# A change to a kernel

A Trainium2 kernel in raw Bass. Each change is traced through the code before it is run; then its result is given, and at the end why.

## The inputs

The reference program's inputs, by name, type and shape:

~~~text
x: float32 [4, 750, 128]
L0_tok_Wl: float32 [124, 128]
L0_tok_bl: float32 [124]
L0_tok_bias: float32 [128]
L0_tok_Wc: float32 [512, 128, 31]
L0_tok_bc: float32 [512]
L0_tok_W2: float32 [128, 512]
L0_tok_b2: float32 [128]
L0_attn_W_qkv: float32 [128, 192]
L0_attn_W_out: float32 [64, 128]
L0_attn_b_out: float32 [128]
L0_ffn_Wa: float32 [3, 160, 160]
L0_ffn_ba: float32 [3, 160]
L0_ffn_Ws: float32 [3, 160, 160]
L0_ffn_bs: float32 [3, 160]
L1_attn_k: float32 [8, 128, 60, 60]
L1_attn_v: float32 [8, 128, 60, 60]
L1_attn_w_qkvs: float32 [128, 128]
L1_attn_fc_w: float32 [128, 128]
L1_attn_fc_b: float32 [128]
L1_attn_gamma: float32 [128]
L1_attn_beta: float32 [128]
L1_ffn_router_w: float32 [64, 128]
L1_ffn_bias: float32 [64]
L1_ffn_shared_w_gate: float32 [2, 64, 128]
L1_ffn_shared_w_up: float32 [2, 64, 128]
L1_ffn_shared_w_down: float32 [2, 128, 64]
L1_ffn_w_gate: float32 [64, 64, 128]
L1_ffn_w_up: float32 [64, 64, 128]
L1_ffn_w_down: float32 [64, 128, 64]
~~~

## The kernel

This version passes the check below. Parts that the changes do not touch are left out, as marked.

~~~python
from contextlib import ExitStack, contextmanager
import numpy as np
import concourse.bass as bass
from concourse import mybir
F32 = mybir.dt.float32
F16 = mybir.dt.float16
ALU = mybir.AluOpType
ACT = mybir.ActivationFunctionType
AX = mybir.AxisListType.X
B, T_IN, C = 4, 750, 128
HEADS, TAPS = 4, 31
HID = 512
MC = HID // 128
T = T_IN - TAPS + 1
P = 120
R = T // P
HALF = T // 2
# ... lines 18 to 24 left out
KEYS = 7200
KW = 128
KT = KEYS // KW
TAIL = KEYS - KT * KW
CH = 4 * KW
NCH = KEYS // CH
TILES = KT + 1
# ... lines 32 to 34 left out
CAP = int(B * T * TOPK * 2.0 / E)
# ... lines 36 to 38 left out
NMC = B * T // MT
# ... lines 40 to 68 left out
QUARTERS = 3 * MC * 4
def max_steps(b):
    first = [at for at in range(QUARTERS) if at % 12 in (1, 2, 3, 5, 6, 9, 10)]
    if b == B - 2:
        return list(zip(first, range(len(first))))
# ... lines 74 to 76 left out
    return list(zip(times, range(len(first), R * NCH + 1)))
def max_slot(n):
    last = dict((k, at) for at, k in max_steps(B - 1))
# ... lines 80 to 82 left out
def side_steps(b):
# ... lines 84 to 87 left out
    if b == B - 1:
        steps.append((QUARTERS - 1, (MAX, 0, "shift", 0)))
    for row, (first, last) in ((mix, MIX_SPAN), (down + attn, ATTN_SPAN)):
        times = [LONG.get(x[2:], 1) for x in row]
        steps += [(first + sum(times[:n]) * (last - first) // sum(times), x) for n, x in enumerate(row)]
# ... lines 93 to 148 left out
for row, at in ((0, 11), (1, 16), (2, 21), (3, 26)):
    SOLO_STEPS += [("pe", "score", row, at), ("dve", "score", row, at + 1), ("act", "score", row, at + 2),
                   ("pe", "turn", row, at + 2), ("act", "turn", row, at + 3), ("pe", "weigh", row, at + 3),
                   ("dve", "weigh", row, at + 4)]
for row, at in ((4, 31), (5, 38)):
    SOLO_STEPS += [("pe", "early", row, at), ("act", "early", row, at + 1), ("pe", "score", row, at + 1),
                   ("dve", "score", row, at + 2), ("act", "score", row, at + 3), ("pe", "front", row, at + 3),
                   ("act", "front", row, at + 4), ("pe", "turn", row, at + 4), ("act", "turn", row, at + 5),
                   ("pe", "weigh", row, at + 5), ("dve", "weigh", row, at + 6)]
# ... lines 158 to 162 left out
def beside(b, engine=None, tile=None, pair=None):
# ... lines 164 to 166 left out
        last = n + 1 == B
# ... lines 168 to 170 left out
    return [x for n, e, t, i, x in steps if (b is None or n == b) and e == engine
            and (tile is None or t == tile) and (pair is None or i == pair)]
# ... lines 173 to 180 left out
class Order:
    def __init__(self, eng, sem):
        self.eng, self.sem, self.base, self.n = eng, sem, 0, 0
    def link(self, ins):
        ins.then_inc(self.sem, 1)
        self.n += 1
        self.eng.wait_ge(self.sem, self.base + self.n)
    @contextmanager
    def loop(self, first, end, per):
        before = self.base + self.n - first * per
        with self.eng.Fori(first, end) as i:
            self.base, self.n = before + i * per, 0
            yield i
            assert self.n == per, f"the body links {self.n} times, not {per}"
        self.base, self.n = before + end * per, 0
class Region:
    def __init__(self, tensor, words):
        self.tensor, self.words, self.at = tensor, words, 0
    def take(self, *shape, dtype=F32):
        n = int(np.prod(shape))
        words = n if dtype == F32 else (n + 1) // 2
        assert self.at + words <= self.words, (self.at + words, self.words)
        piece = self.tensor[:, self.at:self.at + words]
        self.at += words
        if dtype != F32:
            piece = piece.bitcast(dtype)[:, 0:n]
        if len(shape) == 2:
            piece = piece.rearrange("p (a b) -> p a b", a=shape[0])
# ... lines 209 to 214 stand in the diff
        def sb(name, shape, dt=F32):
            return ctx.enter_context(nc.sbuf_tensor(name, shape, dt))
        def sem(name):
            return ctx.enter_context(nc.semaphore(name))
        ps = ctx.enter_context(nc.psum_tensor("ps", [128, 8, 512], F32))
        h = sb("h", [P, B * R, C])
        xres = sb("xres", [P, B * R, C])
        gates = sb("gates", [128, B * T], F16)
        ident = sb("ident", [128, 128])
        ones = sb("ones", [128, 128])
        ones16 = sb("ones16", [128, 128], F16)
        causal = sb("causal", [P, P])
        before = sb("before", [P, P], F16)
        bc_sb = sb("bc_sb", [128, MC])
# ... lines 229 to 234 stand in the diff
        m0 = sb("m0", [128, 128])
        g1 = sb("g1", [128, 128])
        m1 = sb("m1", [128, 128])
        zrow = sb("zrow", [1, 512], F16)
        carry = sb("carry", [P, E])
        stats = sb("stats", [P, R, 6])
        mv = sb("mv", [P, R, 2])
        rstd = sb("rstd", [P, R])
        vare = sb("vare", [P, R])
        power = sb("power", [P, R])
        nbias = sb("nbias", [P, R])
        zero6 = sb("zero6", [P, R])
        mx0 = sb("mx0", [P, R, CHUNKS])
        shift0 = sb("shift0", [P, R, P], F16)
        eps = sb("eps", [P, R])
        idle = sb("idle", [P, 1])
        warm = sb("warm", [128, 1])
        mx2 = sb("mx2", [P, 2])
        nm = sb("nm", [P, R])
        sums = sb("sums", [P, R, 2])
        den = sb("den", [P, R])
        rden = sb("rden", [P, R])
        VT = 144
        KSET = 14952
        REGION_C = 9136
        region_k = Region(sb("region_k", [128, 2 * KSET]), 2 * KSET)
        wc = [[region_k.take(MC, n, 128, dtype=F16) for _ in range(2)] for n in (EV, OD, EV)]
        ys = [[[region_k.take(XP, dtype=F16) for _ in range(2)] for _ in range(3)] for _ in range(2)]
        zz_at = region_k.at
        zz = region_k.take(MC, T)
        k_hi, k_lo, v_hi, v_lo = [], [], [], []
        for n in range(2):
            region_k.at = n * KSET
            k_hi.append(region_k.take(KEYS, dtype=F16))
            k_lo.append(region_k.take(KEYS, dtype=F16))
            v_hi.append(region_k.take(TILES, VT, dtype=F16))
            v_lo.append(region_k.take(TILES, C, dtype=F16))
        region_k.at = 0
        wg_hi, wg_lo, wu_hi, wu_lo, wd_hi, wd_lo = (region_k.take(NSEQ * 128, dtype=F16) for _ in range(6))
        assert region_k.at <= KSET
        region_b = Region(sb("region_b", [128, B * T]), B * T)
        q_hi = region_b.take(B, T, dtype=F16)
        q_lo = region_b.take(B, T, dtype=F16)
        region_b.at = 0
        wc_s = [region_b.take(8, 128) for _ in range(2)]
        x_hi = q_hi.rearrange("p b t -> p (b t)")
        x_lo = q_lo.rearrange("p b t -> p (b t)")
# ... lines 282 to 294 left out
        yT = region_c.take(T)
        qg = region_c.take(T)
        v0 = region_c.take(R, C)[0:P]
        pr = region_c.take(T)[0:P]
        prT = region_c.take(T)[0:P]
# ... lines 300 to 303 left out
        p_hi = [region_c.take(T, dtype=F16) for _ in range(2)]
        p_lo = [region_c.take(T, dtype=F16) for _ in range(2)]
# ... lines 306 to 335 left out
        k16 = region_c.take(CH, dtype=F16)
# ... lines 337 to 341 left out
        vt = [region_c.take(2, CH, dtype=F16) for _ in range(2)]
        vt_tail = region_c.take(2, KW, dtype=F16)
# ... lines 344 to 346 left out
        region_c.at = 2 * T
        xnT = region_c.take(T)
# ... lines 349 to 353 left out
        msk = region_c.take(R, E, dtype=F16)[0:P]
        y0 = region_c.take(R, C)[0:P]
        gate2 = y0[:, :, 0:E]
        gate_t = region_c.take(T)[0:E]
        router_end = region_c.at
        shift = [region_c.take(R, P, dtype=F16)[0:P] for _ in range(2)]
        mxk = region_c.take(R, CHUNKS)[0:P]
        assert region_c.at <= keys_at
        region_c.at = 3 * T
        xn_l = region_c.take(R, C)[0:P]
        v0_l = region_c.take(R, C)[0:P]
        pr_l = region_c.take(T)[0:P]
        assert region_c.at <= router_end
        prT_l = xn_l.rearrange("p r c -> p (r c)")[:, 0:T]
        yT_l, qg_l = (gates32[:, n * T:(n + 1) * T] for n in range(2))
        region_c.at = 0
        ac = [region_c.take(MT) for _ in range(SETS)]
        assert region_c.at <= 2 * T
        region_k.at = KSET
        out_cm = region_k.take(MT)
        sg = [region_k.take(MT) for _ in range(SETS)]
        a_hi = [region_k.take(MT, dtype=F16) for _ in range(SETS)]
        a_lo = [region_k.take(MT, dtype=F16) for _ in range(SETS)]
        fin = region_k.take(MT // P, C)[0:P]
        gt = [gates32[:, n * MT:(n + 1) * MT] for n in range(SETS)]
        gates_dram = nc.dram_tensor("gates_dram", [E, B * T], F32).ap()
        band_dram = nc.dram_tensor("band_dram", [WT, NW, HEADS * WIN], F32).ap()
        names = """mix_in const_in ones_ready warm_done gated_ready dve_own pool_own wprod_ps wprod_sb zero_ready zero_out
            x_in shifted exp_done w_ready ysum_ready y_hi_done y_ready
            shared_full act_read dve_read wc_hi_ready wc_lo_ready wc_sum wc_sum_hi wc_ready
# ... lines 384 to 390 stand in the diff
        s = {n: sem(n) for n in names}
        s_written = [sem(f"band_written{u}") for u in range(2)]
        s_wc = [sem(f"wc_in{u}") for u in range(2)]
        s_band = [sem(f"band_in{u}") for u in range(NBAND)]
        s_kf = [sem(f"kf_in{u}") for u in range(2)]
        s_vf = [sem(f"vf_in{u}") for u in range(2)]
        s_wf = [sem(f"wf_in{u}") for u in range(2)]
        s_tail = sem("tail_in")
        s_gt = [sem(f"gates_in{u}") for u in range(SETS)]
        s_vt = [sem(f"v_turned{u}") for u in range(2)]
        s_vt_tail = sem("v_tail_turned")
        def bank(n, parts=128):
# ... lines 403 to 408 stand in the diff
            return bass.AP(tensor=band_dram.tensor, offset=i * ROW,
                           ap=[[NW * ROW + 1, WT], [WIN, GW * HEADS], [1, TAPS]])
        def taps_of(n):
            piece = wc_f[n % 2].rearrange("p (t c) -> p t c", c=128)
            return piece[:, 0:8], piece[:, 8:16]
        def product_bank(b, m, p):
            return (MC * b + m + p) % 2
        def attn_banks(b):
            return 4
        def band_buffer(b, j):
            if b == 0:
                return (j + 2) % NBAND, j // NBAND + 1
            return j % 2, 1 + NW // 2 * (b - 1) + j // 2 + 1
        def post_bank(b):
            return 5 if b + 1 < B else 7
        def shared(b, what, k, kind=MIX):
            return SHARED[kind, b, what, k][:2]
        mix_loads = [(wl_sb, "WlT"), (mask, "mask"), (ident, "ident"), (tokb, "tok_bias")]
        const_loads = [
            (wq_sb, "WqT"), (wk_sb, "WkT"), (wv_sb, "WvT"), (wo_sb, "Wo"),
            (w1_sb, "W1"), (fc_sb, "fcT"), (bc_sb, "bc"), (w2_sb, "W2T"), (causal, "causal"),
            (before, "before"), (rw_sb, "rwT"), (rb_sb, "rb"),
        ]
        row_loads = ["b2", "bo", "fcb", "gamma", "beta"]
        MIX_IN = 16 * (len(mix_loads) + 1)
        CONST_IN = 16 * (len(const_loads) + len(row_loads))
        block = ctx.enter_context(nc.Block())
        @block.sync
        def _(sp):
# ... lines 438 to 470 left out
            def turn_tail(b):
                sp.wait_ge(s["v_split"], DONE[b, "tail"])
                sp.dma_start_transpose(v_hi[b % 2][:, KT:KT + 1, 0:C], vt_tail[:, 0]).then_inc(s_vt_tail, 16)
                sp.dma_start_transpose(v_lo[b % 2][:, KT:KT + 1, :], vt_tail[:, 1]).then_inc(s_vt_tail, 16)
# ... lines 475 to 484 left out
            for b, c in ITEMS:
                if c == "tail":
# ... lines 487 to 489 left out
                    sp.dma_start(kf_tail, d["k"][b, :, KT * KW:]).then_inc(s_tail, 16)
                    sp.dma_start(vf_tail, d["v"][b, :, KT * KW:]).then_inc(s_tail, 16)
                    continue
                n = TURN[b, c]
                u, at = n % 2, slice(c * CH, (c + 1) * CH)
# ... lines 495 to 509 left out
            sp.wait_ge(s["acc_ps"], B - 1)
            for n in range(3 * NWP):
                if n >= 2:
                    sp.wait_ge(s["wf_done"], n - 1)
# ... lines 514 to 525 left out
            for c in range(NMC):
                sp.wait_ge(s["gates_out"], 16 * ((c * MT + MT - 1) // T + 1))
# ... lines 528 to 536 left out
        def _(pool):
# ... lines 538 to 547 left out
            g.memset(ones16[:], 1.0)
# ... lines 549 to 601 left out
            def split_tail(b):
                kh, kl = k_hi[b % 2], k_lo[b % 2]
                if b == 1:
                    pool.wait_ge(s["prod_full"], 3 * MC * B)
                if b >= 2:
                    pool.wait_ge(s["acc_ps"], b - 1)
                pool.wait_ge(s_tail, 32 * (b + 1))
                own.link(g.tensor_copy(kh[:, KT * KW:], kf_tail))
                g.tensor_tensor(kl[:, KT * KW:], kf_tail, kh[:, KT * KW:], ALU.subtract
# ... lines 611 to 616 left out
            def split(b, c):
                kh, kl = k_hi[b % 2], k_lo[b % 2]
                n = TURN[b, c]
                u, at = n % 2, slice(c * CH, (c + 1) * CH)
# ... lines 621 to 627 left out
                own.link(g.tensor_copy(kh[:, at], kf[u]))
                g.tensor_tensor(kl[:, at], kf[u], kh[:, at], ALU.subtract).then_inc(s["klo_ready"], 1)
# ... lines 630 to 654 left out
            pool.wait_ge(s["acc_ps"], B - 1)
            for n in range(3 * NWP):
                part = slice((n % NWP) * (NSEQ * 128 // NWP), (n % NWP + 1) * (NSEQ * 128 // NWP))
# ... lines 658 to 661 left out
                g.tensor_tensor(lo[:, part], wf[n % 2], hi[:, part], ALU.subtract).then_inc(s["wf_done"], 1)
# ... lines 663 to 671 left out
        def _(act):
# ... lines 673 to 680 left out
            def mix(b, what, k):
# ... lines 682 to 688 left out
                elif what == "band":
                    turn, bk = shared(b, what, k)
                    act.wait_ge(s["shared_full"], turn)
                    a.activation(bandT[k % 2 * (b == 0)], bank(bk, WIN)[:, 0:HEADS * WT], ACT.Copy
                                 ).then_inc(s["act_read"], 1)
                elif what == "split":
                    act.wait_ge(s["ysum_ready"], b + 1)
                    y = ytmp.rearrange("p (n two) -> p n two", two=2)
                    for n, src in enumerate((y[:, :, 0], y[:, :, 1], xsum)):
                        a.activation(ys[b % 2][n][0], src, ACT.Copy).then_inc(s["y_hi_done"], 1)
                elif what == "high":
# ... lines 700 to 702 left out
                    a.activation(wc[0][0][:, k // 2, at:at + 8], e, ACT.Copy, scale=W_SCALE)
                    n = 8 - k % 2
                    a.activation(wc[1][0][:, k // 2, at:at + n], o[:, 0:n], ACT.Copy, scale=W_SCALE
                                 ).then_inc(s["wc_hi_ready"], 1)
                elif what == "sums":
                    act.wait_ge(s["wc_sum"], k + 1)
                    a.activation(wc[2][0][:, k // 2, 8 * (k % 2):8 * (k % 2) + 8], wc_s[k % 2], ACT.Copy, scale=W_SCALE
# ... lines 710 to 717 left out
            def attn(b, what, k):
# ... lines 719 to 721 left out
                elif (what, k) in PAIR_S and what != "value":
# ... lines 723 to 730 left out
                    else:
                        act.wait_ge(s["s_full"], NS * b + PAIR_S[what, k])
                        last = a.activation(halves(yT), two(bk), ACT.Copy)
                    last.then_inc(s["s_free"], 1)
                elif (what, k) == ("query", 0):
                    act.wait_ge(s["t_full"], NT * b + PAIR_T[what, k])
                    a.activation(halves(qg), two(bk + 2), ACT.Copy).then_inc(s["t_free"], 1)
                elif (what, k) == ("query", 1):
                    act.wait_ge(s["t_full"], NT * b + PAIR_T[what, k])
                    a.activation(halves(q_hi[:, b, :]), two(bk + 2), ACT.Copy).then_inc(s["q_hi_done"], 1)
                elif what == "turn":
                    act.wait_ge(s["t_full"], NT * b + PAIR_T[what, k])
                    last = a.activation(prT[:, 0:min(k + 1, 3) * P], bank(bk + 2, P)[:, 0:min(k + 1, 3) * P], ACT.Copy)
                    if k >= 3:
                        last = a.activation(prT[:, HALF:(k + 1) * P], bank(bk + 3, P)[:, 0:(k - 2) * P], ACT.Copy)
                    last.then_inc(s["t_free"], 1)
            def product_done(b, m, p):
                if p:
                    act.wait_ge(s["zneg_ready"], 2 * (MC * b + m) + p)
                    a.activation(zn, zn, ACT.Exp).then_inc(s["zexp_done"], 1)
            for what, k in MIX_ALONE:
                mix(0, what, k)
            def weight_products():
                act.wait_ge(s["wprod_ps"], 1)
                for n, (dst, scale) in enumerate(((g0, 64 ** -0.5), (m0, 1.0), (g1, C ** -0.5), (m1, 1.0))):
                    last = a.activation(dst[:], bank(6)[:, 128 * n:128 * (n + 1)], ACT.Copy, scale=scale)
                last.then_inc(s["wprod_sb"], 1)
            for b in range(B):
                for m, p, quarter, early, steps in layer_order(b):
                    if (b, m, p, quarter) == (0, 1, 0, 0):
                        weight_products()
                    if quarter == 3:
                        product_done(b, m, p)
                    for kind, at, what, k in steps:
                        if kind == MIX:
                            mix(at, what, k)
                        if kind == ATTN:
                            attn(at, what, k)
            def exponentials(b, t, u, parts=KW):
                act.wait_ge(s["st_ps"], TILES * b + t + 1)
                if not isinstance(t, int) or t > 1:
                    act.wait_ge(s["pv_done"], TILES * b + t - 1)
                elif b:
# ... lines 774 to 780 stand in the diff
                half = slice(k * HALF, (k + 1) * HALF)
                n1 = min(k + 1, 4) * P if k < 4 else HALF
                if what == "norm":
                    normalise(xn_l, h[:, b * R:(b + 1) * R, :], 3 * b + 1, range(3 * k, 3 * k + 3))
                    return
                if what == "score":
                    act.wait_ge(s["nmax_ready"], R * b + k + 1)
                    if k < 4:
                        last = a.activation(pr_l[:, 0:n1], bank(5, P)[:, 0:n1], ACT.Exp, bias=nm[:, k:k + 1],
                                            accum_out=sums[:, k, 0:1])
                    else:
                        a.activation(pr_l[:, 0:HALF], pr_l[:, 0:HALF], ACT.Exp, bias=nm[:, k:k + 1],
                                     accum_out=sums[:, k, 0:1])
                        last = a.activation(pr_l[:, HALF:(k + 1) * P], bank(5, P)[:, 0:(k - 2) * P], ACT.Exp,
                                            bias=nm[:, k:k + 1], accum_out=sums[:, k, 1:2])
                    last.then_inc(s["post_free"], 1)
                    return
                act.wait_ge(s["post_full"], USE[SOLO, b, what, k])
                if what == "x":
                    last = a.activation(yT_l[:, half], bank(5)[:, 0:HALF], ACT.Copy)
                elif what == "query":
                    last = a.activation(qg_l[:, half], bank(5)[:, 0:HALF], ACT.Copy)
                elif what == "value":
                    last = a.activation(v0_l[:, 3 * k:3 * k + 3, :].rearrange("p r c -> p (r c)"),
                                        bank(5, P)[:, 0:3 * C], ACT.Copy)
                elif what == "early":
                    last = a.activation(pr_l[:, 0:HALF], bank(5, P)[:, 0:HALF], ACT.Copy)
                elif what == "front":
                    last = a.activation(prT_l[:, 0:HALF], bank(5, P)[:, 0:HALF], ACT.Copy)
                elif k < 4:
                    last = a.activation(prT_l[:, 0:n1], bank(5, P)[:, 0:n1], ACT.Copy)
                else:
                    last = a.activation(prT_l[:, HALF:(k + 1) * P], bank(5, P)[:, 0:(k - 2) * P], ACT.Copy)
                last.then_inc(s["post_free"], 1)
            def end(b, what, k):
                half = slice(k * HALF, (k + 1) * HALF)
# ... lines 817 to 821 left out
                if what == "x":
                    a.activation(xnT[:, half], bank(5)[:, 0:HALF], ACT.Copy).then_inc(s["post_free"], 1)
                else:
                    a.activation(q_hi[:, b, half], bank(5)[:, 0:HALF], ACT.Copy).then_inc(s["q_hi_done"], 1)
            def post(b, what, k):
                bk = post_bank(b)
                half = slice(k * HALF, (k + 1) * HALF)
# ... lines 829 to 831 left out
                elif what == "turn":
                    act.wait_ge(s["post_full"], USE[POST, b, what, k])
                    a.activation(xnT[:, half], bank(bk)[:, 0:HALF], ACT.Copy).then_inc(s["post_free"], 1)
                elif what == "x":
                    act.wait_ge(s["post_full"], USE[POST, b, what, k])
                    a.activation(xnT[:, half], bank(bk)[:, 0:HALF], ACT.Copy)
                    a.activation(q_hi[:, b, half], bank(bk)[:, 0:HALF], ACT.Copy).then_inc(s["post_free"], 1)
# ... lines 839 to 841 left out
                elif what == "gates":
# ... lines 843 to 845 left out
                    a.activation(gate_t[:, half], bank(bk, E)[:, 0:HALF], ACT.Copy).then_inc(s["gate_turned"], 1)
                    act.wait_ge(s["gate_turned"], 2 * b + k + 1)
                    act.sem_inc(s["post_free"], 1)
                    if k == 1:
                        act.dma_start(gates_dram[:, b * T:(b + 1) * T], gate_t).then_inc(s["gates_out"], 16)
            for b in range(B):
                exponentials(b, 0, 0)
                exponentials(b, 1, 1)
                def eight(i, ts=range(8)):
                    for t in ts:
                        exponentials(b, 8 * i + t, t % 2)
                        if isinstance(i, int):
# ... lines 858 to 862 left out
                exponentials(b, KT, 0, TAIL)
                for x in beside(b, "act", KT):
                    step(*x)
                act.wait_ge(s["rden_ready"], b + 1)
                for r in range(3, R):
                    o = (r - 3) * (C + 1)
                    last = a.activation(y0[:, r, :], ps[0:P, 7, o:o + C], ACT.Copy, scale=rden[:, r:r + 1])
                last.then_inc(s["acc_free"], 1)
# ... lines 871 to 874 left out
            def high_part(n, u):
                act.wait_ge(s["a_ready"], n + 1)
                act.wait_ge(s["down_done"], n + 1)
                a.activation(a_hi[u], ac[u], ACT.Copy).then_inc(s["a_hi_ready"], 1)
            def chunk_done(c):
# ... lines 880 to 882 left out
                a.activation(out_cm, bank(sum_bank(c))[:, 0:MT], ACT.Copy, scale=1 / (A_SCALE * X_SCALE)
# ... lines 884 to 896 left out
        def _(dve):
# ... lines 898 to 900 left out
            def mix(b, what, k):
# ... lines 902 to 941 left out
                elif what == "low":
                    dve.wait_ge(s["wc_hi_ready"], k + 1)
                    e, o = taps_of(k)
                    for p, src in enumerate((e, o[:, 0:8 - k % 2])):
                        at = slice(8 * (k % 2), 8 * (k % 2) + src.shape[1])
# ... lines 947 to 952 left out
                elif what == "sums":
                    dve.wait_ge(s["wc_sum_hi"], k + 1)
                    at = slice(8 * (k % 2), 8 * (k % 2) + 8)
# ... lines 956 to 996 left out
            def statistics(src, n, parts=range(3)):
                for part in parts:
# ... lines 999 to 1011 left out
            def attn(b, what, k):
# ... lines 1013 to 1046 left out
                elif (what, k) == ("query", 1):
                    dve.wait_ge(s["q_hi_done"], b + 1)
                    own.link(v.tensor_tensor(halves(q_lo[:, b, :]), two(bk + 2), halves(q_hi[:, b, :]), ALU.subtract))
                    dve.sem_inc(s["t_free"], 1)
                    dve.sem_inc(s["q_done"], 1)
            def shifts(b):
# ... lines 1053 to 1055 left out
                for r in range(R):
                    last = v.tensor_scalar((shift[b % 2] if b else shift0)[:, r, :], ident[0:P, 0:P], nm[:, r:r + 1],
                                           None, ALU.mult)
                last.then_inc(s["shift_ready"], 1)
# ... lines 1060 to 1063 left out
                                    ).then_inc(s["first_free"], 1)
                    dve.wait_ge(s["first_free"], n + 1)
                    return
                dst = mx0[:, n % R, n // R + 1:n // R + 2]
                v.tensor_reduce(dst, bank(max_slot(n), P), AX, ALU.max).then_inc(s["first_free"], 1)
            for what, k in MIX_ALONE:
                mix(0, what, k)
            for b in range(B):
                if b == 0:
                    dve.wait_ge(s["const_in"], CONST_IN)
                for m, p, quarter, early, steps in layer_order(b):
                    for n in early[:1]:
                        first_maximum(n)
                    if quarter == 3:
                        product_done(b, m, p)
                    for n in early[1:]:
                        first_maximum(n)
                    for kind, at, what, k in steps:
                        if kind == MIX:
                            mix(at, what, k)
                        if kind == ATTN:
                            attn(at, what, k)
                        if kind == DOWN:
                            down(at, k)
                        if what == "shift":
                            shifts(0)
            for k in range(2):
                down(B - 1, k)
            def low_part(b, t, u, parts=KW):
# ... lines 1093 to 1098 stand in the diff
            def prepare(b, c, part):
                maximum_of(b, c, (0, 2, 3, 5)[part])
            def prepare_second(b, c, part):
                if part % 2 == 0:
                    maximum_of(b, c, (1, None, 4)[part])
            def prepare_tail(b):
                dve.wait_ge(s["mx_ps"], MAXIMA * (b - 1) + 1)
                v.tensor_reduce(mxk[:, :, 0], bank(4, P)[:, 0:R * TAIL].rearrange("p (r k) -> p r k", r=R),
                                AX, ALU.max).then_inc(s["mx_free"], 1)
            def step(kind, b, what, k):
                {SOLO: solo, END: end, POST: post}[kind](b, what, k)
            def solo(b, what, k):
                x = h[:, b * R:(b + 1) * R, :]
                if what == "stats":
                    statistics(x, 3 * b + 1, (k,))
                elif what == "score":
                    dve.wait_ge(s["post_full"], USE[SOLO, b, what, k])
                    n1 = (k + 1 if k < 4 else k - 2) * P
                    diag = bank(5, P)[:, n1 - P:n1]
                    own.link(v.tensor_tensor(diag, diag, causal[:], ALU.add))
                    last = v.tensor_reduce(mx2[:, 0:1], bank(5, P)[:, 0:n1], AX, ALU.max)
                    if k >= 4:
                        dve.wait_ge(s["post_free"], USE[SOLO, b, "early", k])
                        last = v.tensor_reduce(mx2[:, 1:2], pr_l[:, 0:HALF], AX, ALU.max)
                    own.link(last)
                    own.link(v.tensor_reduce(nm[:, k:k + 1], mx2[:, 0:1 + k // 4], AX, ALU.max, negate=True))
                    dve.sem_inc(s["nmax_ready"], 1)
                else:
                    dve.wait_ge(s["post_full"], USE[SOLO, b, what, k])
# ... lines 1128 to 1132 left out
            def end(b, what, k):
# ... lines 1134 to 1142 left out
                else:
                    half = slice(k * HALF, (k + 1) * HALF)
                    dve.wait_ge(s["q_hi_done"], b + k + 1)
                    own.link(v.tensor_tensor(q_lo[:, b, half], bank(5)[:, 0:HALF], q_hi[:, b, half], ALU.subtract))
                    dve.sem_inc(s["post_free"], 1)
                    dve.sem_inc(s["q_done"], 1)
            def post(b, what, k):
# ... lines 1150 to 1169 left out
                elif what == "low":
                    half = slice(k * HALF, (k + 1) * HALF)
                    dve.wait_ge(s["post_free"], USE[POST, b, "x", k])
                    own.link(v.tensor_tensor(q_lo[:, b, half], xnT[:, half], q_hi[:, b, half], ALU.subtract))
# ... lines 1174 to 1221 left out
            for b in range(B):
                if b + 1 < B:
                    prepare_tail(b + 1)
                def eight(i):
                    for t in range(8):
# ... lines 1227 to 1229 left out
                        if isinstance(i, int):
# ... lines 1231 to 1236 left out
                low_part(b, KT, 0, TAIL)
                if b + 1 < B:
                    shifts(b + 1)
                for x in beside(b, "dve", KT):
                    step(*x)
                dve.wait_ge(s["acc_ps"], b + 1)
# ... lines 1243 to 1245 left out
                dve.sem_inc(s["rden_ready"], 1)
# ... lines 1247 to 1249 left out
                last.then_inc(s["acc_free"], 1)
# ... lines 1251 to 1288 left out
        def _(pe):
# ... lines 1290 to 1314 left out
            def down(b, k):
# ... lines 1316 to 1318 left out
                for r in range(3):
                    t = (3 * k + r) * P
                    for m in range(MC):
                        last = mm(bank(bk, P)[:, r * C:(r + 1) * C], zz[:, m, t:t + P], w2_sb[:, m, :],
# ... lines 1323 to 1369 left out
            def first_maximum(n):
# ... lines 1371 to 1374 left out
                if left is not None:
# ... lines 1376 to 1378 left out
                q, keys = q_hi[:, 0, n % R * P:(n % R + 1) * P], k16[n // R % 2]
                if n == R * NCH:
                    for r in range(R):
                        last = mm(bank(3, P)[:, r * TAIL:(r + 1) * TAIL], q_hi[:, 0, r * P:(r + 1) * P],
# ... lines 1383 to 1386 left out
            def conv(b, m, p, quarter, early):
# ... lines 1388 to 1402 left out
                for j in range(4 * quarter, min(4 * quarter + 4, n)):
                    if j % 4 == 2:
                        for row in early[:1]:
                            first_maximum(row)
# ... lines 1407 to 1411 left out
                for row in early[1:]:
                    first_maximum(row)
# ... lines 1414 to 1423 left out
            for b in range(B):
                for m, p, quarter, early, steps in layer_order(b):
                    conv(b, m, p, quarter, early)
# ... lines 1427 to 1439 left out
            def solo(b, what, k):
                half = slice(k * HALF, (k + 1) * HALF)
# ... lines 1442 to 1455 left out
                elif what in ("early", "score"):
                    at = slice(0, HALF) if what == "early" else slice(HALF if k >= 4 else 0, (k + 1) * P)
                    last = mm(bank(5, P)[:, 0:at.stop - at.start], qg_l[:, k * P:(k + 1) * P], yT_l[:, at],
                              start=True, stop=True)
                elif what in ("front", "turn"):
                    first = 3 if what == "turn" and k >= 4 else 0
                    for t in range(first, 3 if what == "front" else k + 1):
                        last = nc.tensor.transpose(bank(5, P)[:, (t - first) * P:(t - first + 1) * P],
# ... lines 1464 to 1469 left out
            def end(b, what, k):
                half = slice(k * HALF, (k + 1) * HALF)
# ... lines 1472 to 1482 left out
            def post(b, what, k):
# ... lines 1484 to 1487 left out
                if what == "turn":
                    pe.wait_ge(s["acc_free"], 2 * (b + 1))
# ... lines 1490 to 1506 left out
                elif what == "place":
                    pe.wait_ge(s["msk_ready"], b + 1)
                    for r in range(R + 1):
                        o = bank(bk, P)[:, r * E:(r + 1) * E]
                        for t in range(min(r + 1, R)):
                            w = before if t == r else ones16[0:P, 0:P]
                            last = mm(o, w[:] if t == r else w, msk[:, t, :], start=(t == 0),
                                      stop=(t == min(r, R - 1)))
                elif what == "gates":
                    pe.wait_ge(s["gates_ready"], b + 1)
                    for r in range(3):
                        last = nc.tensor.transpose(bank(bk, E)[:, r * P:(r + 1) * P], gate2[:, 3 * k + r, :],
                                                   ident[0:P, 0:P])
                last.then_inc(s["post_full"], 1)
            def maximum_of(b, c2, u, r):
                c = 2 * c2 + u
                pe.wait_ge(s["klo_ready"], 2 + DONE[b, c])
                pe.wait_ge(s["mx_free"], MAXIMA * (b - 1) + 2 + R * c + r)
                mm(bank(4, P), q_hi[:, b, r * P:(r + 1) * P], k_hi[b % 2][:, c * CH:(c + 1) * CH],
                   start=True, stop=True).then_inc(s["mx_ps"], 1)
            def prepare_tail(b):
                pe.wait_ge(s["klo_ready"], 2 + DONE[b, "tail"])
                pe.wait_ge(s["mx_free"], MAXIMA * (b - 1) + 1)
                for r in range(R):
                    last = mm(bank(4, P)[:, r * TAIL:(r + 1) * TAIL], q_hi[:, b, r * P:(r + 1) * P],
                              k_hi[b % 2][:, KT * KW:], start=True, stop=True)
                last.then_inc(s["mx_ps"], 1)
            def key_scores(b, t, u, parts=KW, row=None):
                first = isinstance(t, int) and t < 2
                if b or not first:
                    pe.wait_ge(s["lo_ready"], TILES * b + (0 if first else t - 1))
                if b == 0 and t % 4 == 0:
# ... lines 1539 to 1560 stand in the diff
                vl = v_lo[b % 2][0:parts, at, :].rearrange("p a c -> p (a c)")
                def sums(r, n=C + 1):
                    o = (r % 3) * (C + 1)
                    return ps[0:P, 6 + r // 3, o:o + n]
                if b == 0 and t == KT:
                    pe.wait_ge(s_vt_tail, 32)
                elif b == 0 and t % 4 == 0:
                    n = TURN[b, t // 4]
                    pe.wait_ge(s_vt[n % 2], 32 * (n // 2 + 1))
                if b == 0 and t == 0:
                    pe.wait_ge(s["ones_columns"], 1)
                pe.wait_ge(s["p_hi_ready"], TILES * b + t + 1)
                for r in range(R):
                    ph = p_hi[u][0:parts, r * P:(r + 1) * P]
                    mm(sums(r), ph, vh, start=False, stop=False, skip_group_check=True)
                    mm(sums(r, C), ph, vl, start=False, stop=False, skip_group_check=True)
                if row is not None:
                    maximum_of(b + 1, *row)
                pe.wait_ge(s["lo_ready"], TILES * b + t + 1)
                for r in range(R):
                    last = mm(sums(r), p_lo[u][0:parts, r * P:(r + 1) * P], vh, start=False, stop=False,
                              skip_group_check=True)
                last.then_inc(s["pv_done"], 1)
            def zero_sums(start):
                for w in range(2):
                    last = mm(bank(6 + w, P)[:, 0:3 * (C + 1)], ones16[0:1, 0:P], zrow[:, 0:3 * (C + 1)],
                              start=start, stop=not start, skip_group_check=True)
                return last
            pe.wait_ge(s["s_free"], NS * (B - 1))
            pe.wait_ge(s["t_free"], NT * (B - 1))
            pe.wait_ge(s["q_done"], B - 1)
            for b in range(B):
                if b:
                    pe.wait_ge(s["klo_ready"], 2 + DONE[b, NCH - 1])
                    for n in (TURN[b, NCH - 2], TURN[b, NCH - 1]):
                        pe.wait_ge(s_vt[n % 2], 32 * (n // 2 + 1))
                    pe.wait_ge(s_vt_tail, 32 * (b + 1))
                    pe.wait_ge(s["ones_columns"], 2)
                else:
                    pe.wait_ge(s["prod_free"], 3 * MC * B)
                key_scores(b, 0, 0)
                if b:
                    pe.wait_ge(s["acc_free"], 2 * b)
                zero_sums(True)
                if b == 0:
                    pe.wait_ge(s["first_free"], R * NCH + 1)
                    for k in range(2):
                        down(B - 1, k)
                    pe.wait_ge(s["prod_free"], 3 * MC * B)
# ... lines 1610 to 1617 stand in the diff
                        first, second, third = (((i, u, 3 * (t // 2 % 2) + k) if b + 1 < B else None) for k in range(3))
                        early = first if t % 2 == 0 else None
                        if last and t == 7:
# ... lines 1621 to 1626 stand in the diff
                        if isinstance(i, int):
                            for x in beside(b, "pe", 8 * i + t):
                                step(*x)
                for i in range(EIGHTS):
                    eight(i, i == LAST)
                weigh(b, KT, 0, TAIL)
                zero_sums(False).then_inc(s["acc_ps"], 1)
            def up(n):
                c, sq, u = n // NSEQ, n % NSEQ, n % SETS
                at = bass.ds(c * MT, MT)
                xh, xl = x_hi[:, at], x_lo[:, at]
                pe.wait_ge(s["up_free"], n + 1)
                for k, (wh, wl) in enumerate(((wg_hi, wg_lo), (wu_hi, wu_lo))):
                    o = bank(2 * u + k)[:, 0:MT]
                    mm(o, wh[:, bass.ds(sq * 128, 128)], xh, start=True, stop=False)
                    mm(o, wh[:, bass.ds(sq * 128, 128)], xl, start=False, stop=False)
                    last = mm(o, wl[:, bass.ds(sq * 128, 128)], xh, start=False, stop=True)
                    if k == 0:
                        last.then_inc(s["gate_ps"], 1)
                last.then_inc(s["up_ps"], 1)
            def down(n):
                sq, u, c = n % NSEQ, n % SETS, n // NSEQ
                pe.wait_ge(s["a_lo_ready"], n + 1)
                o = bank(sum_bank(c))[:, 0:MT]
                mm(o, wd_hi[:, bass.ds(sq * C, C)], a_hi[u], start=(sq == 0), stop=False)
                mm(o, wd_hi[:, bass.ds(sq * C, C)], a_lo[u], start=False, stop=False)
                mm(o, wd_lo[:, bass.ds(sq * C, C)], a_hi[u], start=False, stop=(sq == PAIRS)
                   ).then_inc(s["down_done"], 1)
            def chunk_done(c):
# ... lines 1656 to 1660 left out
            pe.wait_ge(s["wf_done"], 3 * NWP)
# ... lines 1662 to 1666 left out
            for n in range(ALLP):
# ... lines 1668 to 1678 left out
                if n == 0:
                    pe.wait_ge(s["acc_free"], 2 * B)
# ... lines 1681 to 1695 left out
def _laid_out(i):
# ... lines 1697 to 1701 left out
    d = {
        "xT": f([xp[b, LEFT:LEFT + TP].T for b in range(B)]),
        "xw": f([xp[b, WT * j:WT * j + WIN] for b in range(B) for j in range(NW)]),
        "WlT": f(np.asarray(i["L0_tok_Wl"]).T),
# ... lines 1706 to 1708 left out
        "bc": f(np.asarray(i["L0_tok_bc"]).reshape(MC, 128).T),
        "W2T": f(np.asarray(i["L0_tok_W2"]).T.reshape(MC, 128, C).transpose(1, 0, 2)),
# ... lines 1711 to 1716 left out
        "fcT": f(np.asarray(i["L1_attn_fc_w"]).T),
# ... lines 1718 to 1720 left out
        "rwT": f(np.asarray(i["L1_ffn_router_w"]).T),
# ... lines 1722 to 1724 left out
    for n, name in enumerate(("WqT", "WkT", "WvT")):
        d[name] = f(qkv[:, 64 * n:64 * (n + 1)].T)
    def pieces(w):
        return w.reshape(128, NWP, NSEQ * 128 // NWP).transpose(1, 0, 2)
    def projection(shared, experts):
        return pieces(np.concatenate([np.asarray(shared), np.asarray(experts)]).reshape(NSEQ * 128, C).T)
# ... lines 1731 to 1746 left out
def kernel(**inputs):
# ... lines 1748 to 1753 left out
    out = nc.dram_tensor("out", (B, T, C), F32, kind="ExternalOutput").ap()
# ... lines 1755 to 1757 left out
~~~

## The check

Each version is built for the chip and then run in the instruction-level simulator with its race detector on. The run must end, and the outputs must be finite and agree with the reference within bounds. A version can fail by a data race, a semaphore race, a deadlock, NaN or inf, wrong values, a read of memory that it has not written, or a refusal by the build. The simulator fills memory that was never written with NaN and refuses most reads of bytes that still belong to an earlier tile.

## Change 1, to the kernel above

~~~diff
--- before.py
+++ after.py
@@ -209,6 +209,7 @@
         if len(shape) == 3:
             piece = piece.rearrange("p (a b c) -> p a b c", a=shape[0], b=shape[1])
         return piece
+SEED_BOTH = 4
 def tower(nc, d, out):
     ctx = ExitStack()
     with ctx:
@@ -229,6 +230,7 @@
         tokb = sb("tokb", [128, 1])
         w2_sb = sb("w2_sb", [128, MC, C])
         rows = sb("rows", [P, 6, C])
+        shiftb = w2_sb[:].rearrange("p m c -> p (m c)").bitcast(F16)[:, 0:T]
         rw_sb = sb("rw_sb", [128, E])
         rb_sb = sb("rb_sb", [1, E])
         g0 = sb("g0", [128, 128])
@@ -384,7 +386,7 @@
             prod_full prod_free zneg_ready zexp_done z_ready ones_columns
             s_full s_free t_full t_free nmax_ready norm_done var_ready rstd_ready q_hi_done q_done
             post_full post_free k16_in k16_ready first_ps first_free klo_ready v_split mx_ps mx_free shift_ready
-            st_ps p_hi_ready exp_sum lo_ready pv_done acc_ps acc_free rden_ready wf_done
+            shift_ps shift_sb seed_act seed_dve st_ps p_hi_ready exp_sum lo_ready pv_done acc_ps acc_free rden_ready wf_done
             shifted_logits logits_exp msk_ready gates_ready gate_turned gates_out
             gate_ps up_ps up_free silu_done a_ready a_hi_ready a_lo_ready down_done
             out_cm_ready out_ps fin_ready fin_out""".split()
@@ -403,6 +405,10 @@
             return ps[0:parts, n]
         def two(n, parts=128):
             return ps[0:parts, n:n + 2, 0:HALF]
+        def act_seeds(b, t):
+            return (KT - 2) * b + t - 1
+        def dve_seeds(t):
+            return t - SEED_BOTH + 1
         def halves(ap):
             return ap.rearrange("p (a b) -> p a b", a=2)
         def band_taps(i):
@@ -774,7 +780,24 @@
                     act.wait_ge(s["pv_done"], TILES * b)
                 st = two(2 * u, parts)
                 a.activation(halves(p_hi[u][0:parts]), st, ACT.Exp).then_inc(s["p_hi_ready"], 1)
+                if t == 0:
+                    spread_shift(b, 1)
+                if t == 1 and b + 1 == B:
+                    spread_shift(b, 0)
+                if 1 <= t < KT - 1:
+                    seed(b, t + 1, 1 - u)
                 a.activation(st, st, ACT.Exp).then_inc(s["exp_sum"], 1)
+            def spread_shift(b, w):
+                act.wait_ge(s["shift_ps"], b + 2 - w)
+                if w == 1 and b:
+                    act.wait_ge(s["seed_act"], act_seeds(b, 1))
+                a.activation(shiftb[:, w * HALF:(w + 1) * HALF], bank(4)[:, 0:HALF], ACT.Copy
+                             ).then_inc(s["shift_sb"], 1)
+            def seed(b, t, u):
+                if t == 2:
+                    act.wait_ge(s["shift_sb"], b + 1)
+                act.wait_ge(s["lo_ready"], TILES * b + t - 1)
+                a.activation(bank(2 * u + 1)[:, 0:HALF], shiftb[:, HALF:T], ACT.Copy).then_inc(s["seed_act"], 1)
             def step(kind, b, what, k):
                 {SOLO: solo, END: end, POST: post}[kind](b, what, k)
             def solo(b, what, k):
@@ -1093,6 +1116,11 @@
                 dve.wait_ge(s["exp_sum"], TILES * b + t + 1)
                 v.tensor_tensor(halves(p_lo[u][0:parts]), two(2 * u, parts), halves(p_hi[u][0:parts]),
                                 ALU.subtract).then_inc(s["lo_ready"], 1)
+                if b + 1 == B and SEED_BOTH <= t + 2 < KT:
+                    if t + 2 == SEED_BOTH:
+                        dve.wait_ge(s["shift_sb"], B + 1)
+                    dve.wait_ge(s["lo_ready"], TILES * b + t + 1)
+                    v.tensor_copy(bank(2 * u)[:, 0:HALF], shiftb[:, 0:HALF]).then_inc(s["seed_dve"], 1)
             def maximum_of(b, c, r):
                 dve.wait_ge(s["mx_ps"], MAXIMA * (b - 1) + 1 + R * c + r + 1)
                 v.tensor_reduce(mxk[:, r, c + 1:c + 2], bank(4, P), AX, ALU.max).then_inc(s["mx_free"], 1)
@@ -1539,22 +1567,29 @@
                     pe.wait_ge(s["klo_ready"], 2 + DONE[b, t // 4 if t < KT else "tail"])
                 at = slice(t * KW, t * KW + parts)
                 kh, kl = k_hi[b % 2][:, at], k_lo[b % 2][:, at]
+                sh = (shift[b % 2] if b else shift0[:]).rearrange("p r q -> p (r q)")
                 for w in range(2):
                     q = slice(w * HALF, (w + 1) * HALF)
-                    mm(bank(2 * u + w, parts)[:, 0:HALF], kh, q_hi[:, b, q], start=True, stop=False)
-                    mm(bank(2 * u + w, parts)[:, 0:HALF], kh, q_lo[:, b, q], start=False, stop=False)
-                if row is not None:
-                    maximum_of(b + 1, *row)
-                for w in range(2):
-                    q = slice(w * HALF, (w + 1) * HALF)
-                    mm(bank(2 * u + w, parts)[:, 0:HALF], kl, q_hi[:, b, q], start=False, stop=False)
-                if isinstance(t, int) and t == 0:
-                    pe.wait_ge(s["shift_ready"], b + 1)
+                    o = bank(2 * u + w, parts)[:, 0:HALF]
+                    seeded = 2 <= t < KT if w else b + 1 == B and SEED_BOTH <= t < KT
+                    if seeded and w:
+                        pe.wait_ge(s["seed_act"], act_seeds(b, t))
+                    elif seeded:
+                        pe.wait_ge(s["seed_dve"], dve_seeds(t))
+                    mm(o, kh, q_hi[:, b, q], start=not seeded, stop=False, skip_group_check=True)
+                    mm(o, kh, q_lo[:, b, q], start=False, stop=False, skip_group_check=True)
+                    if w == 0 and row is not None:
+                        maximum_of(b + 1, *row)
+                    last = mm(o, kl, q_hi[:, b, q], start=False, stop=seeded, skip_group_check=True)
+                    if not seeded:
+                        if t == 0:
+                            pe.wait_ge(s["shift_ready"], b + 1)
+                        last = mm(o, ones16[0:P, 0:parts], sh[:, q], start=False, stop=True, skip_group_check=True)
+                last.then_inc(s["st_ps"], 1)
+            def spread_shift(b, w):
                 sh = (shift[b % 2] if b else shift0[:]).rearrange("p r q -> p (r q)")
-                for w in range(2):
-                    last = mm(bank(2 * u + w, parts)[:, 0:HALF], ones16[0:P, 0:parts],
-                              sh[:, w * HALF:(w + 1) * HALF], start=False, stop=True)
-                last.then_inc(s["st_ps"], 1)
+                mm(bank(4)[:, 0:HALF], ones16[0:P, :], sh[:, w * HALF:(w + 1) * HALF], start=True, stop=True
+                   ).then_inc(s["shift_ps"], 1)
             def weigh(b, t, u, parts=KW, row=None):
                 at = slice(t, t + 1) if isinstance(t, int) else bass.ds(t, 1)
                 vh = v_hi[b % 2][0:parts, at, 0:C + 1].rearrange("p a c -> p (a c)")
@@ -1610,8 +1645,7 @@
                     pe.wait_ge(s["dve_read"], SHARED[DOWN, B - 1, "h", 1][3])
                 if b + 2 == B:
                     pe.wait_ge(s["q_done"], B + 1)
-                if b + 1 < B:
-                    prepare_tail(b + 1)
+                spread_shift(b, 1)
                 def eight(i, last):
                     for t in range(8):
                         u = t // 4
@@ -1621,6 +1655,12 @@
                             key_scores(b, KT, 0, TAIL)
                         else:
                             key_scores(b, 8 * i + t + 1, (t + 1) % 2, row=early)
+                        if i == t == 0:
+                            pe.wait_ge(s["shift_sb"], b + 1)
+                            if b + 1 < B:
+                                prepare_tail(b + 1)
+                            else:
+                                spread_shift(b, 0)
                         if third and t % 2:
                             maximum_of(b + 1, *third)
                         weigh(b, 8 * i + t, t % 2, row=second if t % 2 == 0 else None)
~~~

### Trace

1. Hunks in the diff's order.
- `SEED_BOTH = 4` is a new constant.
- `shiftb` is a new F16 view of `w2_sb`, columns 0 to 719 of 1024.
- Four semaphores are added: `shift_ps`, `shift_sb`, `seed_act`, `seed_dve`.
- `act_seeds` and `dve_seeds` are new counting helpers.
- ACT `exponentials` now calls `spread_shift` (bank 4 to `shiftb`) and `seed` (`shiftb` to bank 2u+1).
- DVE `low_part` copies `shiftb` to bank 2u in the last batch.
- PE `key_scores` has new start flags and new waits, and `maximum_of` now sits in the w == 0 pass. PE also gains a `spread_shift` into bank 4.
- PE `prepare_tail(b + 1)` moves from before `eight` into trip i = t = 0, after `key_scores`. `spread_shift(b, 1)` takes its old place.

2. Constants: T = 720, HALF = 360, R = 6, KT = 56, TAIL = 32, TILES = 57, NCH = 14. One bank takes 360 fp32 columns of 512, so every new operand fits one bank.

3. Is `shiftb` free when ACT writes it? `w2_sb` is read by the PE `down`, whose last printed call is `down(B - 1, k)` at b == 0. `spread_shift(0, 1)` follows it on PE. ACT waits `shift_ps` >= 0 + 2 - 1 = 1, posted by that later matmul. The Trainium skill's TensorE page says that matmuls complete in program order, so the reads of `w2_sb` are over. The DMA that filled `w2_sb` is older still.

4. Do the ACT seed counts agree? `1 <= t < KT - 1` gives t = 1..54, which seeds tiles 2..55, or 54 per batch = KT - 2. `act_seeds(0, 2)` = 1, `act_seeds(0, 30)` = 29, `act_seeds(0, 55)` = 54, `act_seeds(1, 2)` = 55. All of them match.

5. Is the bank drained before an ACT seed? Seeding tile t+1 writes bank 2(1-u)+1, which held tile t-1. The wait is `lo_ready` >= TILES*b + (t+1) - 1 = TILES*b + t, which means tile t-1 has been subtracted by DVE. PE enters that bank for w == 1 only after `seed_act`. Meanwhile PE may write bank 2(1-u), a different bank. The collision suspicion ends at these two waits.

6. DVE seeds run at t + 2 = 4..55. `dve_seeds(4)` = 1 and `dve_seeds(55)` = 52, matching 52 copies. DVE waits for its own `lo_ready` of tile t and then writes bank 2u. PE waits for `seed_dve` before its first matmul there. The output is fp32, a 4-byte dtype, which is legal for a VectorE write to PSUM. The source half was published by `shift_sb` >= B + 1, the (B+1)-th copy, since there is one per batch and one extra in the last.

7. Do the `has_written` bits let the seed be added to? The PSUM page of the Trainium skill says ACT and DVE writes leave the bits alone, and that a matmul without first_mm adds where a bit is set. Tiles 0 and 1 start with start=True and set columns 0..359 on all four quadrants in banks 0 to 3. Nothing printed clears them before tile 55. Tile 56 has `seeded` false, starts afresh and receives the shift by matmul. The seeds are therefore accumulated onto. The shift is a diagonal F16 value summed with zeros, so the round trip through fp32 and F16 is exact.

8. Bank 4 at `spread_shift(b, 1)`: for b >= 1, are DVE's maxima of batch b already read? `key_scores(b, 0, 0)` waits `shift_ready` >= b + 1, posted by DVE `shifts(b)`, which stands after all its maxima on a FIFO engine. For b = 0 PE has waited on `first_free`, `s_free`, `t_free` and `dve_read`. The bank of the shared `down` and the first increment of `mx_free` are in lines left out, so nothing more is claimed there.

9. Now the moved `prepare_tail`. Trip b = 0, i = 0, t = 0 on PE:
- `u = t // 4` = 0.
- `first` = (0, 0, 3*(0//2%2)+0) = (0, 0, 0).
- `early = first if t % 2 == 0` = (0, 0, 0).
- `last` is false here, so `key_scores(b, 8 * i + t + 1, (t + 1) % 2, row=early)` runs as key_scores(0, 1, 1, row=(0,0,0)).
- Only after it stands `if i == t == 0:` with `prepare_tail(b + 1)`.

10. Inside that `key_scores`, at w == 0, `if w == 0 and row is not None: maximum_of(b + 1, *row)` is maximum_of(1, 0, 0, 0), with c = 0. It waits `mx_free` >= MAXIMA*0 + 2 + 0 + 0 = 2. What can bring `mx_free` to 2? PE `prepare_tail(1)` waits `mx_free` >= 1 before it has posted any `mx_ps`, so one initial increment must come from an unprinted line.

11. Could the initial value be 2? The passing protocol makes the n-th use of bank 4 wait for the previous read: the tail waits 1, the first maximum 2, the next 3. An initial value of 2 would have let the maximum at (0,0) overwrite bank 4 while DVE still reduced the tail, which the race detector would have met. So the initial value is 1, and the second increment is DVE `prepare_tail(1)`.

12. DVE side: its batch loop opens with `if b + 1 < B: prepare_tail(b + 1)`, whose first line is `dve.wait_ge(s["mx_ps"], MAXIMA * (b - 1) + 1)`, that is `mx_ps` >= 1. The only PE increments of `mx_ps` are in `maximum_of` and `prepare_tail`. PE stands in `maximum_of` before its increment, and `prepare_tail` lies behind it in PE's queue. So PE waits for `mx_free` = 2 from DVE, and DVE waits for `mx_ps` = 1 from PE.

13. Can another engine break the cycle? ACT does `exponentials(0, 0)` and copies `shiftb`, then at tile 1 waits `st_ps` >= 2, which PE posts only at the end of this same `key_scores`. ACT posts neither semaphore in the printed lines. DVE has not reached `low_part`. All three engines stop.

14. Would the rest of the trip be sound? `shift_sb` >= b + 1 before bank 4 is reused is a right guard for the tail and for `spread_shift(b, 0)`. The early maximum, however, stands ahead of that guard as well, so it would also threaten bank 4 before ACT's copy. The `mx_free` wait stops it first.

15. Weighing: the seeding, counts, bits and dtypes hold. The order of the first maximum against the tail is inverted on PE and not on DVE, and this is met on every schedule in the first batch. The forecast is a deadlock at `maximum_of(1, 0, 0, 0)`, with DVE held in `prepare_tail(1)`.

Verdict before the run: it deadlocks (chance of passing: 3 in 100).

### Result

The version deadlocked.

~~~text
DeadlockException: Deadlock detected!
simulate(): machine quiescent with 32 timeline(s) still parked — deadlock:
  core 0 I-14456: parked on SemWait { wait: SyncWait { sync_type: semaphore, id: 151, ant_name: Some("mx_free"), wait_mode: sem_ge_imm, wait_value: Some(2), wait_reg: None }, receive_overhead_ns: 29 }
  core 0 I-1503: parked on SemWait { wait: SyncWait { sync_type: semaphore, id: 138, ant_name: Some("var_ready"), wait_mode: sem_ge_imm, wait_value: Some(10), wait_reg: None }, receive_overhead_ns: 8 }
  core 0 I-230: parked on SemWait { wait: SyncWait { sync_type: semaphore, id: 148, ant_name: Some("klo_ready"), wait_mode: sem_ge_imm, wait_value: Some(10), wait_reg: None }, receive_overhead_ns: 0 }
  core 0 I-3053: parked on SemWait { wait: SyncWait { sync_type: semaphore, id: 157, ant_name: Some("st_ps"), wait_mode: sem_ge_imm, wait_value: Some(2), wait_reg: None }, receive_overhead_ns: 8 }
[cut]
~~~

## Trying a fix

Steps 9 to 12 found this fault: `mx_free` >= 2 is PE's wait in `maximum_of(1, 0, 0, 0)`, and `st_ps` >= 2 is ACT's at tile 1. The list is cut before any `mx_ps` entry. The first maximum must follow the tail, behind `shift_sb`, in each batch that has a successor.

~~~diff
--- before.py
+++ after.py
@@ -1651,5 +1651,5 @@
                         u = t // 4
                         first, second, third = (((i, u, 3 * (t // 2 % 2) + k) if b + 1 < B else None) for k in range(3))
-                        early = first if t % 2 == 0 else None
+                        early = first if t % 2 == 0 and (i or t) else None
                         if last and t == 7:
                             key_scores(b, KT, 0, TAIL)
@@ -1660,4 +1660,5 @@
                             if b + 1 < B:
                                 prepare_tail(b + 1)
+                                maximum_of(b + 1, *first)
                             else:
                                 spread_shift(b, 0)
~~~

Tile 1's scores now need no maximum, so `st_ps` reaches 2. Then come ACT's copy of bank 4, the tail, the maximum (0, 0) and the one in `weigh`, in the order that `mx_free` counts. The number of `mx_ps` increments is unchanged. The risk is a fault hidden so far: the seeds' bits or banks, or a left-out user of bank 4 before the first `spread_shift`. The printed waits make a pass likely. Chance of passing: 80 in 100.

The patched version passed the check.

The run confirms that the deadlock is gone and shows no second fault in the simulator; the patched version was not run on a chip. The patch cures the fault: PE now issues the tail and then the first maximum, both behind `shift_sb`. It gives up only the place of that one maximum inside tile 1's `key_scores`; the seeding and the deferred tail stay. The two edits were tested together, so neither is proven alone. The try's "Then come ACT's copy of bank 4" gives that copy too late a place: it waits only for `shift_ps` in `exponentials(0, 0)`, and does not need `st_ps` to reach 2.

## Why change 1 failed

The deciding rule comes from the code: two in-order queues that take turns through a pair of counted semaphores must take them in the same order. Before the change, `prepare_tail` stood ahead of `eight`, which kept PE and DVE in step.

A chip would hang too, since the Trainium skill's page on debugging hangs names unsatisfiable semaphore waits as a cause (not run).

The trace in hindsight. Steps 9, 10 and 12 decided it, and they hold: the early row is (0, 0, 0), its wait is for 2, and DVE's tail needs an `mx_ps` that PE has not posted.

Step 7's "Nothing printed clears them before tile 55" is too wide. At w == 0 every unseeded tile, such as 2 and 3, starts with start=True and clears the bits of bank 0 or 2. The same matmul sets columns 0..359 again, so the step's conclusion stands.

Recounted: 54 ACT seeds per batch, 52 DVE seeds in the last batch, `act_seeds(1, 2)` = 55, and 1024 F16 columns in `w2_sb`.

Step 11 inferred that a left-out line brings `mx_free` to 1; the park at 2 shows that the value stayed below 2. Step 8 left bank 4 at b = 0 open on left-out lines; the pass of the patched version settles it for the simulator. The hazard of step 14, the first maximum ahead of the `shift_sb` wait, is gone in the patched version.

To carry over. When a call that takes a turn in a counted handshake is moved later in one engine's queue, list every call it now falls behind that uses the same semaphores, including one hidden in a `row=` argument, and compare the order with the partner engine's.
